# A change to a kernel

A Trainium2 kernel in raw Bass. Each change is traced through the code before it is run; then its result is given, and at the end why.

## The kernel

This version passes the check below.

~~~python
from contextlib import ExitStack
import concourse.bass as bass
from concourse import mybir
P = 128
B = 32
HALVES = 2
W = HALVES * B
GATES = 3
WSCALE = 256.0
DT = 0.01
HALF = 0.5 * DT
EPS = 0.08
ALPHA = 0.7
BETA = 0.8
CLAMP = 20.0
X = HALF * EPS * BETA
GAM = DT * EPS / 6.0
PE_ = 1 + 2 * (1 - X) + 2 * (1 - X + X * X) + (1 - 2 * X + 2 * X**2 - 2 * X**3)
P_OF_P0 = 1.0 - GAM * PE_ * BETA
P_CONST = GAM * PE_ * ALPHA
P_OF_Q = [GAM * (1 - 2 * X + 2 * X**2 - 2 * X**3), GAM * (2 - 2 * X + 2 * X**2), GAM * (2 - 2 * X), GAM]
STEP = [HALF, HALF, DT, DT / 6.0]
BASE_OF_E = [0.0, -HALF * HALF * EPS, -DT * HALF * EPS * (1 - X), -DT * DT * EPS / 6 * (1 - X + X * X)]
BASE_OF_P0 = [-STEP[s] - BETA * BASE_OF_E[s] for s in range(4)]
BASE_CONST = [ALPHA * BASE_OF_E[s] for s in range(4)]
BASE_OF_Q = [
    [],
    [1 - HALF * HALF * EPS],
    [1 + DT * HALF * EPS * X, -DT * HALF * EPS],
    [-1 / 3 - DT * DT * EPS / 6 * X * X, 1 / 3 + DT * DT * EPS / 6 * X, 2 / 3 - DT * DT * EPS / 6],
]
SELF = [1 + HALF, HALF, DT, 1 / 3 + DT / 6]
def build(nc, x_in, cond_in, wih_in, whh_in, bih_in, bhh_in, coup_in, fbias_in, out):
    f32 = mybir.dt.float32
    f16 = mybir.dt.float16
    ALU = mybir.AluOpType
    ACT = mybir.ActivationFunctionType
    T = x_in.shape[1]
    N3 = wih_in.shape[2]
    ND = coup_in.shape[2]
    ctx = ExitStack()
    with ctx:
        def sb(name, shape, dt=f32):
            return ctx.enter_context(nc.sbuf_tensor(name, shape, dt))
        def pb(name):
            return ctx.enter_context(nc.psum_tensor(name, [P, 512], f32))
        def sem(name):
            return ctx.enter_context(nc.semaphore(name))
        x = sb("x", [P, T * W])
        xb = sb("xb", [P, T * W])
        xhl = sb("xhl", [P, T * 2 * W], f16)
        outb = sb("outb", [P, T * W])
        wih = sb("wih", [P, 2, N3])
        whh = sb("whh", [P, 2, N3])
        coup = sb("coup", [P, 2, ND])
        fbias = sb("fbias", [P, 2])
        brow = sb("brow", [P, N3])
        wih1, wih2 = sb("wih1", [P, 2, N3], f16), sb("wih2", [P, 2, N3], f16)
        whh1, whh2 = sb("whh1", [P, 2, N3], f16), sb("whh2", [P, 2, N3], f16)
        cp1, cp2 = sb("cp1", [P, 2, ND], f16), sb("cp2", [P, 2, ND], f16)
        bsp = sb("bsp", [P, N3], f16)
        pick_both, pick_ih, pick_hh = sb("pick_both", [P, B], f16), sb("pick_ih", [P, B], f16), sb("pick_hh", [P, B], f16)
        h, h1, h2 = sb("h", [P, W]), sb("h1", [P, W], f16), sb("h2", [P, W], f16)
        tr, tz, z, n = sb("tr", [P, W]), sb("tz", [P, W]), sb("z", [P, W]), sb("n", [P, W])
        rh, npre, dhn, zd = sb("rh", [P, W]), sb("npre", [P, W]), sb("dhn", [P, W]), sb("zd", [P, W])
        drive = sb("drive", [P, W])
        qraw = sb("qraw", [P, W])
        q = [sb(f"q{s}", [P, W]) for s in range(4)]
        p0, praw = sb("p0", [P, W]), sb("praw", [P, W])
        t32, t1, t2 = sb("t32", [P, W]), sb("t1", [P, W], f16), sb("t2", [P, W], f16)
        sq, cub, rest = sb("sq", [P, W]), sb("cub", [P, W]), sb("rest", [P, W])
        sdrive = [sb(f"sdrive{s}", [P, W]) for s in range(4)]
        sp0 = [sb(f"sp0_{s}", [P, W]) for s in range(4)]
        base = [[sb(f"base{s}_{r}", [P, W]) for r in range(s + 1)] for s in range(4)]
        base0p = sb("base0p", [P, W])
        pq = [sb(f"pq{r}", [P, W]) for r in range(3)]
        pacc0 = sb("pacc0", [P, W])
        pacc = [sb(f"pacc_{r}", [P, W]) for r in range(3)]
        ps_c, ps_r, ps_z, ps_h, ps_i = pb("ps_c"), pb("ps_r"), pb("ps_z"), pb("ps_h"), pb("ps_i")
        ld_x, ld_wih, ld_whh, ld_coup, ld_b, ld_state, ld_fb = (sem(k) for k in (
            "ld_x", "ld_wih", "ld_whh", "ld_coup", "ld_b", "ld_state", "ld_fb"))
        brow_zero, picks, picks0 = sem("brow_zero"), sem("picks"), sem("picks0")
        hi_x, hi_wih, hi_whh, hi_coup, hi_b, hi_h = (sem(k) for k in ("hi_x", "hi_wih", "hi_whh", "hi_coup", "hi_b", "hi_h"))
        lo_x, lo_wih, lo_whh, lo_coup, lo_b, lo_h = (sem(k) for k in ("lo_x", "lo_wih", "lo_whh", "lo_coup", "lo_b", "lo_h"))
        xb_ready = sem("xb_ready")
        g_rz, g_h, g_r, g_rh, g_np, g_n, g_d, g_z, g_zd, g_hn, g_h1, g_dr = (
            sem("g0_" + k) for k in ("rz", "h", "r", "rh", "np", "n", "d", "z", "zd", "hn", "h1", "dr"))
        rh_ready, h2_ready, qraw_ready, p0_ready, x1_ready, base0p_ready = (
            sem(k) for k in ("rh_ready", "h2_ready", "qraw_ready", "p0_ready", "x1_ready", "base0p_ready"))
        sdrive_ready = sem("sdrive_ready")
        tr_ready, z_ready, tz_ready, zs_ready, m_ready, npre_ready, n_ready, dhn_ready, zd_ready, h_ready = (
            sem(k) for k in ("tr_ready", "z_ready", "tz_ready", "zs_ready", "m_ready", "npre_ready", "n_ready", "dhn_ready",
                             "zd_ready", "h_ready"))
        h1_ready, drive_ready, sdrive0_ready = sem("h1_ready"), sem("drive_ready"), sem("sdrive0_ready")
        q_ready = [sem(f"q_ready{s}") for s in range(4)]
        t1_ready = [sem(f"t1_ready{s}") for s in range(4)]
        t32_ready = [sem(f"t32_ready{s}") for s in range(4)]
        t2_ready = [sem(f"t2_ready{s}") for s in range(4)]
        c_ready = [sem(f"c_ready{s}") for s in range(4)]
        sq_ready = [sem(f"sq_ready{s}") for s in range(4)]
        cub_ready = [sem(f"cub_ready{s}") for s in range(4)]
        rest_ready = [sem(f"rest_ready{s}") for s in range(4)]
        sp0_ready = sem("sp0_ready")
        base_ready = [[sem(f"base_ready{s}_{r}") for r in range(s + 1)] for s in range(4)]
        pq_ready = [sem(f"pq_ready{r}") for r in range(3)]
        pacc_ready = [sem(f"pacc_ready{r}") for r in range(3)]
        praw_ready = sem("praw_ready")
        out_ready, stored = sem("out_ready"), sem("stored")
        def wait(eng, s, value):
            if not isinstance(value, int) or value > 0:
                eng.wait_ge(s, value)
        def at(t, width):
            return bass.ds(t * width, width)
        def loop(eng, body):
            body(1)
            with eng.Fori(2, T - 1) as i:
                body(i)
            body(T - 1, last_gru=True)
            body(T, last=True)
        block = ctx.enter_context(nc.Block())
        @block.sync
        def _(sp):
            for t in (h, qraw, p0):
                sp.dma_start(t[:, :], cond_in).then_inc(ld_state, 16)
            sp.dma_start(wih[:, :, :], wih_in).then_inc(ld_wih, 16)
            sp.dma_start(x[:, :], x_in.rearrange("p t w -> p (t w)")).then_inc(ld_x, 16)
            sp.dma_start(coup[:, :, :], coup_in).then_inc(ld_coup, 16)
            def body(k):
                sp.wait_ge(out_ready, k)
                sp.dma_start(out[bass.ds(k - 1, 1), :, :].rearrange("o p w -> p (o w)"), outb[:, at(k - 1, W)]).then_inc(stored, 16)
            with sp.Fori(1, T + 1) as k:
                body(k)
            sp.wait_ge(stored, 16 * T)
        @block.gpsimd
        def _(pool):
            pool.memset(brow[:, :], 0.0).then_inc(brow_zero, 1)
            pool.memset(pick_both[:, :], 1.0).then_inc(picks, 1)
            pool.memset(pick_ih[:, :], 0.0).then_inc(picks0, 1)
            pool.memset(pick_hh[:, :], 0.0).then_inc(picks0, 1)
            pool.wait_ge(picks0, 2)
            for r in (0, 64):
                pool.memset(pick_ih[r : r + 32, :], 1.0).then_inc(picks, 1)
                pool.memset(pick_hh[r + 32 : r + 64, :], 1.0).then_inc(picks, 1)
            pool.wait_ge(picks, 5)
            pool.wait_ge(ld_x, 16)
            pool.wait_ge(ld_fb, 16)
            xv = x[:, :].rearrange("p (t k b) -> p t k b", k=HALVES, b=B)
            xbv = xb[:, :].rearrange("p (t k b) -> p t k b", k=HALVES, b=B)
            for k in range(HALVES):
                pool.tensor_scalar(xbv[:, :, k, :], xv[:, :, k, :], fbias[:, k : k + 1], None, ALU.add).then_inc(xb_ready, 1)
            pool.wait_ge(g_n, 1)
            pool.tensor_tensor(dhn[:, :], h[:, :], n[:, :], ALU.subtract).then_inc(g_d, 1)
            pool.wait_ge(g_d, 1)
            pool.wait_ge(g_z, 1)
            pool.tensor_tensor(zd[:, :], z[:, :], dhn[:, :], ALU.mult).then_inc(g_zd, 1)
            pool.wait_ge(g_zd, 1)
            pool.tensor_tensor(h[:, :], n[:, :], zd[:, :], ALU.add).then_inc(g_hn, 1)
            pool.wait_ge(g_hn, 1)
            pool.wait_ge(xb_ready, 2)
            pool.tensor_tensor(drive[:, :], xb[:, 0:W], h[:, :], ALU.add).then_inc(g_dr, 1)
            pool.wait_ge(g_h1, 1)
            pool.tensor_tensor(h2[:, :], h[:, :], h1[:, :], ALU.subtract).then_inc(h2_ready, 1)
            def body(i, last_gru=False, last=False):
                first = isinstance(i, int) and i == 1
                pool.wait_ge(sp0_ready, i)
                for s in range(1, 4):
                    pool.tensor_tensor(base[s][0][:, :], sp0[s][:, :], sdrive[s][:, :], ALU.add).then_inc(base_ready[s][0], 1)
                pool.wait_ge(pq_ready[0], i)
                pool.tensor_tensor(outb[:, at(i - 1, W)], x[:, at(i - 1, W)], h[:, :], ALU.add).then_inc(x1_ready, 1)
                if not first:
                    prev = outb[:, at(i - 2, W)]
                    pool.wait_ge(x1_ready, i - 1)
                    pool.tensor_tensor(prev, prev, q[0][:, :], ALU.add).then_inc(out_ready, 1)
                if not last:
                    pool.tensor_tensor(pacc[0][:, :], pacc0[:, :], pq[0][:, :], ALU.add).then_inc(pacc_ready[0], 1)
                    pool.wait_ge(pacc_ready[0], i)
                    pool.wait_ge(pq_ready[1], i)
                    pool.tensor_tensor(pacc[1][:, :], pacc[0][:, :], pq[1][:, :], ALU.add).then_inc(pacc_ready[1], 1)
                    pool.wait_ge(n_ready, i)
                    pool.tensor_tensor(dhn[:, :], h[:, :], n[:, :], ALU.subtract).then_inc(dhn_ready, 1)
                    pool.wait_ge(dhn_ready, i)
                    pool.tensor_tensor(zd[:, :], z[:, :], dhn[:, :], ALU.mult).then_inc(zd_ready, 1)
                    pool.wait_ge(zd_ready, i)
                    pool.tensor_tensor(h[:, :], n[:, :], zd[:, :], ALU.add).then_inc(h_ready, 1)
                    pool.wait_ge(h_ready, i)
                    pool.tensor_tensor(drive[:, :], xb[:, at(i, W)], h[:, :], ALU.add).then_inc(drive_ready, 1)
                    if not last_gru:
                        pool.wait_ge(h1_ready, i)
                        pool.tensor_tensor(h2[:, :], h[:, :], h1[:, :], ALU.subtract).then_inc(h2_ready, 1)
                    pool.wait_ge(pacc_ready[1], i)
                    pool.wait_ge(pq_ready[2], i)
                    pool.tensor_tensor(pacc[2][:, :], pacc[1][:, :], pq[2][:, :], ALU.add).then_inc(pacc_ready[2], 1)
            loop(pool, body)
            pool.wait_ge(q_ready[0], T + 1)
            pool.wait_ge(x1_ready, T)
            pool.tensor_tensor(outb[:, at(T - 1, W)], outb[:, at(T - 1, W)], q[0][:, :], ALU.add).then_inc(out_ready, 1)
        @block.tensor
        def _(pe):
            r_cols, z_cols, n_cols = 0, HALVES, 2 * HALVES
            def mm(ps, half, w, k, tile, mov, start):
                return pe.matmul(ps[:, half * B : (half + 1) * B], w[:, k, tile * P : (tile + 1) * P], mov,
                                 start=start, stop=True, skip_group_check=True)
            def x_part(ps, first_tile, t, pick):
                for half in range(HALVES):
                    tile = first_tile + half
                    pe.matmul(ps[:, half * B : (half + 1) * B], bsp[:, tile * P : (tile + 1) * P], pick[:, :],
                              start=half == 0, stop=True, skip_group_check=True)
                    for k in range(2):
                        xk = [xhl[:, bass.ds(t * 2 * W + part * W + k * B, B)] for part in range(2)]
                        mm(ps, half, wih1, k, tile, xk[0], False)
                        mm(ps, half, wih2, k, tile, xk[0], False)
                        last = mm(ps, half, wih1, k, tile, xk[1], False)
                return last
            def hn_bias():
                for half in range(HALVES):
                    tile = n_cols + half
                    last = pe.matmul(ps_h[:, half * B : (half + 1) * B], bsp[:, tile * P : (tile + 1) * P], pick_hh[:, :],
                                     start=half == 0, stop=True, skip_group_check=True)
                return last
            def h_part(ps, first_tile):
                for half in range(HALVES):
                    tile = first_tile + half
                    for k in range(2):
                        mm(ps, half, whh1, k, tile, h1[:, k * B : (k + 1) * B], False)
                        mm(ps, half, whh2, k, tile, h1[:, k * B : (k + 1) * B], False)
                        last = mm(ps, half, whh1, k, tile, h2[:, k * B : (k + 1) * B], False)
                return last
            pe.wait_ge(picks, 5)
            pe.wait_ge(lo_b, 1)
            pe.wait_ge(lo_x, 1)
            pe.wait_ge(lo_wih, 1)
            x_part(ps_r, r_cols, 0, pick_both)
            x_part(ps_i, n_cols, 0, pick_ih)
            x_part(ps_z, z_cols, 0, pick_both)
            hn_bias()
            pe.wait_ge(lo_whh, 1)
            pe.wait_ge(lo_h, 1)
            h_part(ps_r, r_cols)
            h_part(ps_z, z_cols).then_inc(g_rz, 1)
            h_part(ps_h, n_cols).then_inc(g_h, 1)
            pe.wait_ge(g_z, 1)
            x_part(ps_r, r_cols, 1, pick_both)
            x_part(ps_z, z_cols, 1, pick_both)
            pe.wait_ge(g_np, 1)
            x_part(ps_i, n_cols, 1, pick_ih)
            hn_bias()
            pe.wait_ge(h2_ready, 1)
            h_part(ps_r, r_cols)
            h_part(ps_h, n_cols).then_inc(rh_ready, 1)
            def coupling_hi():
                for half in range(HALVES):
                    for k in range(2):
                        tk = t1[:, k * B : (k + 1) * B]
                        mm(ps_c, half, cp1, k, half, tk, half == 0 and k == 0)
                        mm(ps_c, half, cp2, k, half, tk, False)
            def coupling_lo():
                for half in range(HALVES):
                    for k in range(2):
                        last = mm(ps_c, half, cp1, k, half, t2[:, k * B : (k + 1) * B], False)
                return last
            pe.wait_ge(lo_coup, 1)
            def body(i, last_gru=False, last=False):
                for s in range(4):
                    pe.wait_ge(t1_ready[s], i)
                    coupling_hi()
                    pe.wait_ge(t2_ready[s], i)
                    coupling_lo().then_inc(c_ready[s], 1)
                    if last:
                        continue
                    if s == 0:
                        h_part(ps_z, z_cols).then_inc(z_ready, 1)
                        if not last_gru:
                            pe.wait_ge(tr_ready, i)
                            x_part(ps_r, r_cols, i + 1, pick_both)
                    if s == 2 and not last_gru:
                        pe.wait_ge(npre_ready, i)
                        pe.wait_ge(tz_ready, i)
                        x_part(ps_i, n_cols, i + 1, pick_ih)
                        x_part(ps_z, z_cols, i + 1, pick_both)
                        hn_bias()
                    if s == 3 and not last_gru:
                        pe.wait_ge(h2_ready, i + 1)
                        h_part(ps_r, r_cols)
                        h_part(ps_h, n_cols).then_inc(rh_ready, 1)
            loop(pe, body)
        @block.scalar
        def _(act):
            act.dma_start(whh[:, :, :], whh_in).then_inc(ld_whh, 16)
            act.dma_start(fbias[:, :], fbias_in).then_inc(ld_fb, 16)
            act.wait_ge(brow_zero, 1)
            for r in (0, 64):
                act.dma_start(brow[r : r + 1, :], bih_in).then_inc(ld_b, 16)
                act.dma_start(brow[r + 32 : r + 33, :], bhh_in).then_inc(ld_b, 16)
            def affine(out_, in_, scale, shift=0.0):
                return act.activation(out_, in_, ACT.Copy, scale=scale, bias=shift)
            act.wait_ge(ld_state, 48)
            affine(h1[:, :], h[:, :], 1.0).then_inc(hi_h, 1)
            act.wait_ge(ld_b, 64)
            affine(bsp[:, :], brow[:, :], WSCALE).then_inc(hi_b, 1)
            act.wait_ge(ld_wih, 16)
            affine(wih1[:, :, :], wih[:, :, :], WSCALE).then_inc(hi_wih, 1)
            act.wait_ge(ld_x, 16)
            xv = x[:, :].rearrange("p (t w) -> p t w", w=W)
            xhlv = xhl[:, :].rearrange("p (t a w) -> p t a w", a=2, w=W)
            affine(xhlv[:, :, 0, :], xv, 1.0).then_inc(hi_x, 1)
            act.wait_ge(ld_whh, 16)
            affine(whh1[:, :, :], whh[:, :, :], WSCALE).then_inc(hi_whh, 1)
            act.wait_ge(ld_coup, 16)
            affine(cp1[:, :, :], coup[:, :, :], WSCALE).then_inc(hi_coup, 1)
            act.wait_ge(g_rz, 1)
            act.activation(tr[:, :], ps_r[:, 0:W], ACT.Tanh, scale=0.5 / WSCALE).then_inc(g_r, 1)
            act.activation(tz[:, :], ps_z[:, 0:W], ACT.Tanh, scale=0.5 / WSCALE).then_inc(g_r, 1)
            act.wait_ge(g_r, 2)
            affine(z[:, :], tz[:, :], 0.5, 0.5).then_inc(g_z, 1)
            act.wait_ge(g_np, 1)
            act.activation(n[:, :], npre[:, :], ACT.Tanh, scale=1.0 / WSCALE).then_inc(g_n, 1)
            act.wait_ge(g_hn, 1)
            affine(h1[:, :], h[:, :], 1.0).then_inc(g_h1, 1)
            act.wait_ge(g_dr, 1)
            for s in range(4):
                affine(sdrive[s][:, :], drive[:, :], STEP[s], BASE_CONST[s]).then_inc(sdrive_ready, 1)
            def body(i, last_gru=False, last=False):
                for s in range(4):
                    qs = qraw if s == 0 else q[s]
                    act.wait_ge(qraw_ready if s == 0 else q_ready[s], i)
                    act.activation(t1[:, :], qs[:, :], ACT.Tanh).then_inc(t1_ready[s], 1)
                    act.activation(t32[:, :], qs[:, :], ACT.Tanh).then_inc(t32_ready[s], 1)
                    if s == 0:
                        act.wait_ge(p0_ready, i)
                        for r in range(1, 4):
                            ins = affine(sp0[r][:, :], p0[:, :], BASE_OF_P0[r])
                        ins.then_inc(sp0_ready, 1)
                        if not last:
                            affine(pacc0[:, :], p0[:, :], P_OF_P0, P_CONST)
                        act.wait_ge(q_ready[0], i)
                        affine(pq[0][:, :], q[0][:, :], P_OF_Q[0]).then_inc(pq_ready[0], 1)
                        if not last:
                            act.wait_ge(rh_ready, i)
                            act.activation(tr[:, :], ps_r[:, 0:W], ACT.Tanh, scale=0.5 / WSCALE).then_inc(tr_ready, 1)
                    if last:
                        continue
                    if s == 1:
                        affine(pq[1][:, :], q[1][:, :], P_OF_Q[1]).then_inc(pq_ready[1], 1)
                        act.wait_ge(z_ready, i)
                        act.activation(tz[:, :], ps_z[:, 0:W], ACT.Tanh, scale=0.5 / WSCALE).then_inc(tz_ready, 1)
                        act.wait_ge(tz_ready, i)
                        affine(z[:, :], tz[:, :], 0.5, 0.5).then_inc(zs_ready, 1)
                        act.wait_ge(npre_ready, i)
                        act.activation(n[:, :], npre[:, :], ACT.Tanh, scale=1.0 / WSCALE).then_inc(n_ready, 1)
                    if s == 2:
                        affine(pq[2][:, :], q[2][:, :], P_OF_Q[2]).then_inc(pq_ready[2], 1)
                        if not last_gru:
                            act.wait_ge(h_ready, i)
                            affine(h1[:, :], h[:, :], 1.0).then_inc(h1_ready, 1)
                    if s == 3:
                        act.wait_ge(drive_ready, i)
                        affine(sdrive[0][:, :], drive[:, :], STEP[0], BASE_CONST[0]).then_inc(sdrive0_ready, 1)
                        for r in range(1, 4):
                            affine(sdrive[r][:, :], drive[:, :], STEP[r], BASE_CONST[r])
            loop(act, body)
        @block.vector
        def _(dve):
            def stt(out_, in0, scalar, in1, op0=ALU.mult, op1=ALU.add):
                return dve.scalar_tensor_tensor(out_, in0, scalar, in1, op0, op1)
            def clip(out_, in_):
                return dve.tensor_scalar(out_, in_, CLAMP, -CLAMP, ALU.min, ALU.max)
            def base_of_p0():
                return stt(base0p[:, :], p0[:, :], BASE_OF_P0[0], sdrive[0][:, :])
            dve.wait_ge(hi_h, 1)
            dve.tensor_tensor(h2[:, :], h[:, :], h1[:, :], ALU.subtract).then_inc(lo_h, 1)
            dve.wait_ge(hi_b, 1)
            stt(bsp[64:128, :], brow[64:128, :], WSCALE, bsp[64:128, :], op1=ALU.subtract).then_inc(lo_b, 1)
            dve.wait_ge(hi_wih, 1)
            stt(wih2[:, :, :], wih[:, :, :], WSCALE, wih1[:, :, :], op1=ALU.subtract).then_inc(lo_wih, 1)
            dve.wait_ge(hi_x, 1)
            xv = x[:, :].rearrange("p (t w) -> p t w", w=W)
            xhlv = xhl[:, :].rearrange("p (t a w) -> p t a w", a=2, w=W)
            dve.tensor_tensor(xhlv[:, :, 1, :], xv, xhlv[:, :, 0, :], ALU.subtract).then_inc(lo_x, 1)
            dve.wait_ge(hi_whh, 1)
            stt(whh2[:, :, :], whh[:, :, :], WSCALE, whh1[:, :, :], op1=ALU.subtract).then_inc(lo_whh, 1)
            dve.wait_ge(hi_coup, 1)
            stt(cp2[:, :, :], coup[:, :, :], WSCALE, cp1[:, :, :], op1=ALU.subtract).then_inc(lo_coup, 1)
            dve.wait_ge(g_h, 1)
            dve.wait_ge(g_r, 2)
            stt(rh[:, :], tr[:, :], 1.0, ps_h[:, 0:W], ALU.add, ALU.mult).then_inc(g_rh, 1)
            dve.wait_ge(g_rh, 1)
            stt(npre[:, :], rh[:, :], 0.5, ps_i[:, 0:W]).then_inc(g_np, 1)
            dve.wait_ge(ld_state, 48)
            dve.tensor_copy(q[0][:, :], qraw[:, :]).then_inc(qraw_ready, 1)
            dve.tensor_copy(praw[:, :], p0[:, :]).then_inc(p0_ready, 1)
            dve.wait_ge(sdrive_ready, 4)
            base_of_p0().then_inc(base0p_ready, 1)
            def base_term(s, r, i):
                dve.wait_ge(base_ready[s][r], i)
                return stt(base[s][r + 1][:, :], q[r][:, :], BASE_OF_Q[s][r], base[s][r][:, :]).then_inc(base_ready[s][r + 1], 1)
            def tanh_rest(s, i):
                dve.wait_ge(t32_ready[s], i)
                dve.tensor_tensor(t2[:, :], t32[:, :], t1[:, :], ALU.subtract).then_inc(t2_ready[s], 1)
            def advance(s, i, dst, ready):
                dve.wait_ge(rest_ready[s], i)
                dve.wait_ge(c_ready[s], i)
                stt(dst[:, :], ps_c[:, 0:W], STEP[s] / WSCALE, rest[:, :]).then_inc(ready, 1)
            def body(i, last_gru=False, last=False):
                first = isinstance(i, int) and i == 1
                dve.wait_ge(qraw_ready, i)
                if first:
                    dve.tensor_copy(q[0][:, :], qraw[:, :]).then_inc(q_ready[0], 1)
                else:
                    clip(q[0][:, :], qraw[:, :]).then_inc(q_ready[0], 1)
                dve.tensor_tensor(sq[:, :], qraw[:, :], qraw[:, :], ALU.mult).then_inc(sq_ready[0], 1)
                dve.wait_ge(q_ready[0], i)
                dve.wait_ge(base0p_ready, i)
                stt(base[0][0][:, :], q[0][:, :], SELF[0], base0p[:, :]).then_inc(base_ready[0][0], 1)
                dve.wait_ge(sq_ready[0], i)
                if first:
                    dve.tensor_tensor(cub[:, :], sq[:, :], q[0][:, :], ALU.mult).then_inc(cub_ready[0], 1)
                else:
                    stt(cub[:, :], sq[:, :], CLAMP * CLAMP, q[0][:, :], ALU.min, ALU.mult).then_inc(cub_ready[0], 1)
                tanh_rest(0, i)
                dve.wait_ge(cub_ready[0], i)
                dve.wait_ge(base_ready[0][0], i)
                stt(rest[:, :], cub[:, :], -STEP[0] / 3, base[0][0][:, :]).then_inc(rest_ready[0], 1)
                base_term(1, 0, i)
                advance(0, i, q[1], q_ready[1])
                for s in range(1, 4):
                    if s == 2:
                        base_term(3, 0, i)
                    if s == 3:
                        base_term(3, 2, i)
                    dve.wait_ge(q_ready[s], i)
                    stt(sq[:, :], q[s][:, :], STEP[s] / 3, q[s][:, :], ALU.mult, ALU.mult).then_inc(sq_ready[s], 1)
                    if s == 1 and not last:
                        dve.wait_ge(tr_ready, i)
                        stt(rh[:, :], tr[:, :], 1.0, ps_h[:, 0:W], ALU.add, ALU.mult).then_inc(m_ready, 1)
                    if s == 2:
                        base_term(2, 1, i)
                    if s == 3 and not last:
                        dve.wait_ge(pacc_ready[2], i)
                        stt(praw[:, :], q[3][:, :], P_OF_Q[3], pacc[2][:, :]).then_inc(praw_ready, 1)
                    dve.wait_ge(sq_ready[s], i)
                    stt(cub[:, :], sq[:, :], SELF[s], q[s][:, :], ALU.subtract, ALU.mult).then_inc(cub_ready[s], 1)
                    tanh_rest(s, i)
                    dve.wait_ge(cub_ready[s], i)
                    dve.wait_ge(base_ready[s][s], i)
                    dve.tensor_tensor(rest[:, :], base[s][s][:, :], cub[:, :], ALU.subtract).then_inc(rest_ready[s], 1)
                    if s == 1:
                        if not last:
                            dve.wait_ge(m_ready, i)
                            stt(npre[:, :], rh[:, :], 0.5, ps_i[:, 0:W]).then_inc(npre_ready, 1)
                        base_term(2, 0, i)
                    if s == 2:
                        base_term(3, 1, i)
                    if s == 3 and not last:
                        dve.wait_ge(praw_ready, i)
                        clip(p0[:, :], praw[:, :]).then_inc(p0_ready, 1)
                    if s < 3:
                        advance(s, i, q[s + 1], q_ready[s + 1])
                    else:
                        advance(s, i, qraw, qraw_ready)
                if not last:
                    dve.wait_ge(p0_ready, i + 1)
                    dve.wait_ge(sdrive0_ready, i)
                    base_of_p0().then_inc(base0p_ready, 1)
            loop(dve, body)
            dve.wait_ge(qraw_ready, T + 1)
            dve.wait_ge(out_ready, T - 1)
            clip(q[0][:, :], qraw[:, :]).then_inc(q_ready[0], 1)
def kernel(x, cond_2048, L0_cond_W_ih, L0_cond_W_hh, L0_cond_b_ih, L0_cond_b_hh, L1_cond_coupling, L1_cond_bias):
    import concourse.bacc as bacc
    import numpy as np
    from concourse.bass_utils import run_bass_kernel_spmd
    def features_first(a):
        a = np.asarray(a)
        return np.ascontiguousarray(np.moveaxis(a.reshape(HALVES, P, *a.shape[1:]), 0, 1))
    x, cond = np.asarray(x), np.asarray(cond_2048)
    nb, T, D = x.shape
    xt = features_first(x.transpose(2, 1, 0))
    arrays = {
        "x": np.ascontiguousarray(xt.transpose(0, 2, 1, 3)).reshape(P, T, W),
        "cond": features_first(cond.T).reshape(P, W),
        "wih": features_first(L0_cond_W_ih),
        "whh": features_first(L0_cond_W_hh),
        "bih": np.asarray(L0_cond_b_ih).reshape(1, -1),
        "bhh": np.asarray(L0_cond_b_hh).reshape(1, -1),
        "coup": features_first(np.asarray(L1_cond_coupling).T),
        "fbias": features_first(L1_cond_bias).reshape(P, HALVES),
    }
    nc = bacc.Bacc("TRN2", target_bir_lowering=False, num_devices=1)
    args = [nc.dram_tensor(k + "_dram", a.shape, mybir.dt.from_np(a.dtype), kind="ExternalInput").ap() for k, a in arrays.items()]
    out = nc.dram_tensor("out_dram", (T, P, W), mybir.dt.from_np(np.dtype("float32")), kind="ExternalOutput").ap()
    build(nc, *args, out)
    got = run_bass_kernel_spmd(nc, [{k + "_dram": a for k, a in arrays.items()}], core_ids=[0]).results[0]["out_dram"]
    return np.ascontiguousarray(np.asarray(got).reshape(T, P, HALVES, nb).transpose(3, 0, 2, 1)).reshape(nb, T, D)
~~~

## The check

Each version is built for the chip and then run in the instruction-level simulator with its race detector on. The run must end, and the outputs must be finite and agree with the reference within bounds. A version can fail by a data race, a semaphore race, a deadlock, NaN or inf, wrong values, a read of memory that it has not written, or a refusal by the build. The simulator fills memory that was never written with NaN and refuses most reads of bytes that still belong to an earlier tile. The race detector takes semaphore waits and drains, with what follows from them, as order. Queue order serves between TensorE's matmuls and transposes, except in the row-tile case below; on another engine it does not order a compute instruction's write after an earlier compute instruction's read, whatever the distance. It also counts as data races, when nothing orders them, two engines on one PSUM bank and 32-partition quadrant, reads included; two matmuls from different row tiles of one tiling mode into one bank and quadrant; and two Pool instructions in which different Q7 cores both read or both write the same 16 partitions, the cores being counted from each operand's start partition. A wait on an engine's compute instruction covers its earlier compute instructions. Most reads of SBUF or PSUM bytes last written under another tensor's name are refused, padding included.

## Change 1, to the kernel above

~~~diff
--- before.py
+++ after.py
@@ -20,16 +20,19 @@
 P_CONST = GAM * PE_ * ALPHA
 P_OF_Q = [GAM * (1 - 2 * X + 2 * X**2 - 2 * X**3), GAM * (2 - 2 * X + 2 * X**2), GAM * (2 - 2 * X), GAM]
 STEP = [HALF, HALF, DT, DT / 6.0]
+UNIT = [WSCALE / s for s in STEP]
+SHIFT = [0.0, 1.0, 1.0, 2.0 / 3.0]
 BASE_OF_E = [0.0, -HALF * HALF * EPS, -DT * HALF * EPS * (1 - X), -DT * DT * EPS / 6 * (1 - X + X * X)]
-BASE_OF_P0 = [-STEP[s] - BETA * BASE_OF_E[s] for s in range(4)]
-BASE_CONST = [ALPHA * BASE_OF_E[s] for s in range(4)]
+BASE_OF_P0 = [UNIT[s] * (-STEP[s] - BETA * BASE_OF_E[s]) for s in range(4)]
+BASE_CONST = [UNIT[s] * ALPHA * BASE_OF_E[s] for s in range(4)]
 BASE_OF_Q = [
     [],
-    [1 - HALF * HALF * EPS],
-    [1 + DT * HALF * EPS * X, -DT * HALF * EPS],
-    [-1 / 3 - DT * DT * EPS / 6 * X * X, 1 / 3 + DT * DT * EPS / 6 * X, 2 / 3 - DT * DT * EPS / 6],
+    [UNIT[1] * (1 - HALF * HALF * EPS)],
+    [UNIT[2] * (1 + DT * HALF * EPS * X), UNIT[2] * -DT * HALF * EPS],
+    [UNIT[3] * (-1 / 3 - DT * DT * EPS / 6 * X * X), UNIT[3] * (1 / 3 + DT * DT * EPS / 6 * X),
+     UNIT[3] * (2 / 3 - DT * DT * EPS / 6)],
 ]
-SELF = [1 + HALF, HALF, DT, 1 / 3 + DT / 6]
+SELF = [1 + HALF, SHIFT[1] + HALF, SHIFT[2] + DT, SHIFT[3] + 1 / 3 + DT / 6]
 def build(nc, x_in, cond_in, wih_in, whh_in, bih_in, bhh_in, coup_in, fbias_in, out):
     f32 = mybir.dt.float32
     f16 = mybir.dt.float16
@@ -67,16 +70,16 @@
         qraw = sb("qraw", [P, W])
         q = [sb(f"q{s}", [P, W]) for s in range(4)]
         p0, praw = sb("p0", [P, W]), sb("praw", [P, W])
-        t32, t1, t2 = sb("t32", [P, W]), sb("t1", [P, W], f16), sb("t2", [P, W], f16)
+        t1, t2 = sb("t1", [P, W], f16), sb("t2", [P, W], f16)
         sq, cub, rest = sb("sq", [P, W]), sb("cub", [P, W]), sb("rest", [P, W])
-        sdrive = [sb(f"sdrive{s}", [P, W]) for s in range(4)]
+        sdrive, selfq = sb("sdrive", [P, W]), sb("selfq", [P, W])
         sp0 = [sb(f"sp0_{s}", [P, W]) for s in range(4)]
         base = [[sb(f"base{s}_{r}", [P, W]) for r in range(s + 1)] for s in range(4)]
-        base0p = sb("base0p", [P, W])
         pq = [sb(f"pq{r}", [P, W]) for r in range(3)]
         pacc0 = sb("pacc0", [P, W])
         pacc = [sb(f"pacc_{r}", [P, W]) for r in range(3)]
         ps_c, ps_r, ps_z, ps_h, ps_i = pb("ps_c"), pb("ps_r"), pb("ps_z"), pb("ps_h"), pb("ps_i")
+        t32, q_act = pb("t32")[:, 0:W], pb("q_act")[:, 0:W]
         ld_x, ld_wih, ld_whh, ld_coup, ld_b, ld_state, ld_fb = (sem(k) for k in (
             "ld_x", "ld_wih", "ld_whh", "ld_coup", "ld_b", "ld_state", "ld_fb"))
         brow_zero, picks, picks0 = sem("brow_zero"), sem("picks"), sem("picks0")
@@ -85,9 +88,12 @@
         xb_ready = sem("xb_ready")
         g_rz, g_h, g_r, g_rh, g_np, g_n, g_d, g_z, g_zd, g_hn, g_h1, g_dr = (
             sem("g0_" + k) for k in ("rz", "h", "r", "rh", "np", "n", "d", "z", "zd", "hn", "h1", "dr"))
-        rh_ready, h2_ready, qraw_ready, p0_ready, x1_ready, base0p_ready = (
-            sem(k) for k in ("rh_ready", "h2_ready", "qraw_ready", "p0_ready", "x1_ready", "base0p_ready"))
+        rh_ready, h2_ready, qraw_ready, p0_ready, x1_ready, seed0_ready = (
+            sem(k) for k in ("rh_ready", "h2_ready", "qraw_ready", "p0_ready", "x1_ready", "seed0_ready"))
         sdrive_ready = sem("sdrive_ready")
+        qact_ready = [sem(f"qact_ready{s}") for s in range(4)]
+        seed_ready = [seed0_ready] + [sem(f"seed_ready{s}") for s in range(1, 4)]
+        selfq_ready, ps_c_open = sem("selfq_ready"), sem("ps_c_open")
         tr_ready, z_ready, tz_ready, zs_ready, m_ready, npre_ready, n_ready, dhn_ready, zd_ready, h_ready = (
             sem(k) for k in ("tr_ready", "z_ready", "tz_ready", "zs_ready", "m_ready", "npre_ready", "n_ready", "dhn_ready",
                              "zd_ready", "h_ready"))
@@ -99,8 +105,8 @@
         c_ready = [sem(f"c_ready{s}") for s in range(4)]
         sq_ready = [sem(f"sq_ready{s}") for s in range(4)]
         cub_ready = [sem(f"cub_ready{s}") for s in range(4)]
-        rest_ready = [sem(f"rest_ready{s}") for s in range(4)]
-        sp0_ready = sem("sp0_ready")
+        rest_ready = sem("rest_ready")
+        sp0_ready = [sem(f"sp0_ready{s}") for s in range(4)]
         base_ready = [[sem(f"base_ready{s}_{r}") for r in range(s + 1)] for s in range(4)]
         pq_ready = [sem(f"pq_ready{r}") for r in range(3)]
         pacc_ready = [sem(f"pacc_ready{r}") for r in range(3)]
@@ -113,7 +119,7 @@
             return bass.ds(t * width, width)
         def loop(eng, body):
             body(1)
-            with eng.Fori(2, T - 1) as i:
+            for i in range(2, T - 1):
                 body(i)
             body(T - 1, last_gru=True)
             body(T, last=True)
@@ -162,9 +168,9 @@
             pool.tensor_tensor(h2[:, :], h[:, :], h1[:, :], ALU.subtract).then_inc(h2_ready, 1)
             def body(i, last_gru=False, last=False):
                 first = isinstance(i, int) and i == 1
-                pool.wait_ge(sp0_ready, i)
                 for s in range(1, 4):
-                    pool.tensor_tensor(base[s][0][:, :], sp0[s][:, :], sdrive[s][:, :], ALU.add).then_inc(base_ready[s][0], 1)
+                    pool.wait_ge(sp0_ready[s], i)
+                    pool.tensor_tensor(base[s][0][:, :], sp0[s][:, :], sdrive[:, :], ALU.add).then_inc(base_ready[s][0], 1)
                 pool.wait_ge(pq_ready[0], i)
                 pool.tensor_tensor(outb[:, at(i - 1, W)], x[:, at(i - 1, W)], h[:, :], ALU.add).then_inc(x1_ready, 1)
                 if not first:
@@ -180,6 +186,9 @@
                     pool.tensor_tensor(dhn[:, :], h[:, :], n[:, :], ALU.subtract).then_inc(dhn_ready, 1)
                     pool.wait_ge(dhn_ready, i)
                     pool.tensor_tensor(zd[:, :], z[:, :], dhn[:, :], ALU.mult).then_inc(zd_ready, 1)
+                    pool.wait_ge(pacc_ready[1], i)
+                    pool.wait_ge(pq_ready[2], i)
+                    pool.tensor_tensor(pacc[2][:, :], pacc[1][:, :], pq[2][:, :], ALU.add).then_inc(pacc_ready[2], 1)
                     pool.wait_ge(zd_ready, i)
                     pool.tensor_tensor(h[:, :], n[:, :], zd[:, :], ALU.add).then_inc(h_ready, 1)
                     pool.wait_ge(h_ready, i)
@@ -187,9 +196,6 @@
                     if not last_gru:
                         pool.wait_ge(h1_ready, i)
                         pool.tensor_tensor(h2[:, :], h[:, :], h1[:, :], ALU.subtract).then_inc(h2_ready, 1)
-                    pool.wait_ge(pacc_ready[1], i)
-                    pool.wait_ge(pq_ready[2], i)
-                    pool.tensor_tensor(pacc[2][:, :], pacc[1][:, :], pq[2][:, :], ALU.add).then_inc(pacc_ready[2], 1)
             loop(pool, body)
             pool.wait_ge(q_ready[0], T + 1)
             pool.wait_ge(x1_ready, T)
@@ -227,6 +233,9 @@
                 return last
             pe.wait_ge(picks, 5)
             pe.wait_ge(lo_b, 1)
+            pe.matmul(ps_c[:, 0:B], bsp[:, 0:P], pick_both[:, :], start=True, stop=True, skip_group_check=True)
+            pe.matmul(ps_c[:, B:W], bsp[:, 0:P], pick_both[:, :], start=False, stop=True,
+                      skip_group_check=True).then_inc(ps_c_open, 1)
             pe.wait_ge(lo_x, 1)
             pe.wait_ge(lo_wih, 1)
             x_part(ps_r, r_cols, 0, pick_both)
@@ -251,7 +260,7 @@
                 for half in range(HALVES):
                     for k in range(2):
                         tk = t1[:, k * B : (k + 1) * B]
-                        mm(ps_c, half, cp1, k, half, tk, half == 0 and k == 0)
+                        mm(ps_c, half, cp1, k, half, tk, False)
                         mm(ps_c, half, cp2, k, half, tk, False)
             def coupling_lo():
                 for half in range(HALVES):
@@ -261,6 +270,7 @@
             pe.wait_ge(lo_coup, 1)
             def body(i, last_gru=False, last=False):
                 for s in range(4):
+                    pe.wait_ge(seed_ready[s], i)
                     pe.wait_ge(t1_ready[s], i)
                     coupling_hi()
                     pe.wait_ge(t2_ready[s], i)
@@ -317,29 +327,29 @@
             act.wait_ge(g_hn, 1)
             affine(h1[:, :], h[:, :], 1.0).then_inc(g_h1, 1)
             act.wait_ge(g_dr, 1)
-            for s in range(4):
-                affine(sdrive[s][:, :], drive[:, :], STEP[s], BASE_CONST[s]).then_inc(sdrive_ready, 1)
+            affine(sdrive[:, :], drive[:, :], WSCALE).then_inc(sdrive_ready, 1)
             def body(i, last_gru=False, last=False):
                 for s in range(4):
-                    qs = qraw if s == 0 else q[s]
-                    act.wait_ge(qraw_ready if s == 0 else q_ready[s], i)
-                    act.activation(t1[:, :], qs[:, :], ACT.Tanh).then_inc(t1_ready[s], 1)
-                    act.activation(t32[:, :], qs[:, :], ACT.Tanh).then_inc(t32_ready[s], 1)
+                    act.wait_ge(qact_ready[s], i)
+                    act.activation(t1[:, :], q_act, ACT.Tanh).then_inc(t1_ready[s], 1)
+                    act.activation(t32, q_act, ACT.Tanh).then_inc(t32_ready[s], 1)
+                    act.activation(sq[:, :], q_act, ACT.Square, scale=(STEP[s] / 3) ** 0.5).then_inc(sq_ready[s], 1)
                     if s == 0:
-                        act.wait_ge(p0_ready, i)
-                        for r in range(1, 4):
-                            ins = affine(sp0[r][:, :], p0[:, :], BASE_OF_P0[r])
-                        ins.then_inc(sp0_ready, 1)
-                        if not last:
-                            affine(pacc0[:, :], p0[:, :], P_OF_P0, P_CONST)
-                        act.wait_ge(q_ready[0], i)
-                        affine(pq[0][:, :], q[0][:, :], P_OF_Q[0]).then_inc(pq_ready[0], 1)
                         if not last:
                             act.wait_ge(rh_ready, i)
                             act.activation(tr[:, :], ps_r[:, 0:W], ACT.Tanh, scale=0.5 / WSCALE).then_inc(tr_ready, 1)
+                        act.wait_ge(q_ready[0], i)
+                        affine(selfq[:, :], q[0][:, :], SELF[0]).then_inc(selfq_ready, 1)
+                        act.wait_ge(p0_ready, i)
+                        for r in range(1, 4):
+                            affine(sp0[r][:, :], p0[:, :], BASE_OF_P0[r], BASE_CONST[r]).then_inc(sp0_ready[r], 1)
+                        if not last:
+                            affine(pacc0[:, :], p0[:, :], P_OF_P0, P_CONST)
+                        affine(pq[0][:, :], q[0][:, :], P_OF_Q[0]).then_inc(pq_ready[0], 1)
                     if last:
                         continue
                     if s == 1:
+                        act.wait_ge(q_ready[1], i)
                         affine(pq[1][:, :], q[1][:, :], P_OF_Q[1]).then_inc(pq_ready[1], 1)
                         act.wait_ge(z_ready, i)
                         act.activation(tz[:, :], ps_z[:, 0:W], ACT.Tanh, scale=0.5 / WSCALE).then_inc(tz_ready, 1)
@@ -348,15 +358,14 @@
                         act.wait_ge(npre_ready, i)
                         act.activation(n[:, :], npre[:, :], ACT.Tanh, scale=1.0 / WSCALE).then_inc(n_ready, 1)
                     if s == 2:
+                        act.wait_ge(q_ready[2], i)
                         affine(pq[2][:, :], q[2][:, :], P_OF_Q[2]).then_inc(pq_ready[2], 1)
+                    if s == 3:
                         if not last_gru:
                             act.wait_ge(h_ready, i)
                             affine(h1[:, :], h[:, :], 1.0).then_inc(h1_ready, 1)
-                    if s == 3:
                         act.wait_ge(drive_ready, i)
-                        affine(sdrive[0][:, :], drive[:, :], STEP[0], BASE_CONST[0]).then_inc(sdrive0_ready, 1)
-                        for r in range(1, 4):
-                            affine(sdrive[r][:, :], drive[:, :], STEP[r], BASE_CONST[r])
+                        affine(sdrive[:, :], drive[:, :], WSCALE).then_inc(sdrive0_ready, 1)
             loop(act, body)
         @block.vector
         def _(dve):
@@ -364,8 +373,8 @@
                 return dve.scalar_tensor_tensor(out_, in0, scalar, in1, op0, op1)
             def clip(out_, in_):
                 return dve.tensor_scalar(out_, in_, CLAMP, -CLAMP, ALU.min, ALU.max)
-            def base_of_p0():
-                return stt(base0p[:, :], p0[:, :], BASE_OF_P0[0], sdrive[0][:, :])
+            def seed_0():
+                return stt(ps_c[:, 0:W], p0[:, :], BASE_OF_P0[0], sdrive[:, :])
             dve.wait_ge(hi_h, 1)
             dve.tensor_tensor(h2[:, :], h[:, :], h1[:, :], ALU.subtract).then_inc(lo_h, 1)
             dve.wait_ge(hi_b, 1)
@@ -386,20 +395,42 @@
             dve.wait_ge(g_rh, 1)
             stt(npre[:, :], rh[:, :], 0.5, ps_i[:, 0:W]).then_inc(g_np, 1)
             dve.wait_ge(ld_state, 48)
+            dve.tensor_copy(q_act, qraw[:, :]).then_inc(qact_ready[0], 1)
             dve.tensor_copy(q[0][:, :], qraw[:, :]).then_inc(qraw_ready, 1)
             dve.tensor_copy(praw[:, :], p0[:, :]).then_inc(p0_ready, 1)
-            dve.wait_ge(sdrive_ready, 4)
-            base_of_p0().then_inc(base0p_ready, 1)
+            dve.wait_ge(sdrive_ready, 1)
+            dve.wait_ge(ps_c_open, 1)
+            seed_0().then_inc(seed0_ready, 1)
             def base_term(s, r, i):
                 dve.wait_ge(base_ready[s][r], i)
                 return stt(base[s][r + 1][:, :], q[r][:, :], BASE_OF_Q[s][r], base[s][r][:, :]).then_inc(base_ready[s][r + 1], 1)
             def tanh_rest(s, i):
                 dve.wait_ge(t32_ready[s], i)
                 dve.tensor_tensor(t2[:, :], t32[:, :], t1[:, :], ALU.subtract).then_inc(t2_ready[s], 1)
-            def advance(s, i, dst, ready):
-                dve.wait_ge(rest_ready[s], i)
-                dve.wait_ge(c_ready[s], i)
-                stt(dst[:, :], ps_c[:, 0:W], STEP[s] / WSCALE, rest[:, :]).then_inc(ready, 1)
+            def advance(s, i, dst, dst_ready, act_ready):
+                if s == 0:
+                    dve.wait_ge(rest_ready, i)
+                    dve.wait_ge(c_ready[s], i)
+                else:
+                    dve.wait_ge(c_ready[s], i)
+                    dve.wait_ge(cub_ready[s], i)
+                own, op = (rest, ALU.add) if s == 0 else (cub, ALU.subtract)
+                stt(q_act, ps_c[:, 0:W], STEP[s] / WSCALE, own[:, :], op1=op).then_inc(act_ready, 1)
+                stt(dst[:, :], ps_c[:, 0:W], STEP[s] / WSCALE, own[:, :], op1=op).then_inc(dst_ready, 1)
+            def cube(s, i, first=False):
+                dve.wait_ge(q_ready[s], i)
+                dve.wait_ge(sq_ready[s], i)
+                if s > 0:
+                    ins = stt(cub[:, :], sq[:, :], SELF[s], q[s][:, :], ALU.subtract, ALU.mult)
+                elif first:
+                    ins = dve.tensor_tensor(cub[:, :], sq[:, :], q[0][:, :], ALU.mult)
+                else:
+                    ins = stt(cub[:, :], sq[:, :], STEP[0] / 3 * CLAMP * CLAMP, q[0][:, :], ALU.min, ALU.mult)
+                ins.then_inc(cub_ready[s], 1)
+            def seed(s, i):
+                dve.wait_ge(q_ready[s], i)
+                dve.wait_ge(base_ready[s][s], i)
+                stt(ps_c[:, 0:W], q[s][:, :], -SHIFT[s] * UNIT[s], base[s][s][:, :]).then_inc(seed_ready[s], 1)
             def body(i, last_gru=False, last=False):
                 first = isinstance(i, int) and i == 1
                 dve.wait_ge(qraw_ready, i)
@@ -407,60 +438,45 @@
                     dve.tensor_copy(q[0][:, :], qraw[:, :]).then_inc(q_ready[0], 1)
                 else:
                     clip(q[0][:, :], qraw[:, :]).then_inc(q_ready[0], 1)
-                dve.tensor_tensor(sq[:, :], qraw[:, :], qraw[:, :], ALU.mult).then_inc(sq_ready[0], 1)
-                dve.wait_ge(q_ready[0], i)
-                dve.wait_ge(base0p_ready, i)
-                stt(base[0][0][:, :], q[0][:, :], SELF[0], base0p[:, :]).then_inc(base_ready[0][0], 1)
-                dve.wait_ge(sq_ready[0], i)
-                if first:
-                    dve.tensor_tensor(cub[:, :], sq[:, :], q[0][:, :], ALU.mult).then_inc(cub_ready[0], 1)
-                else:
-                    stt(cub[:, :], sq[:, :], CLAMP * CLAMP, q[0][:, :], ALU.min, ALU.mult).then_inc(cub_ready[0], 1)
                 tanh_rest(0, i)
+                cube(0, i, first)
+                if not last:
+                    dve.wait_ge(tr_ready, i)
+                    stt(rh[:, :], tr[:, :], 1.0, ps_h[:, 0:W], ALU.add, ALU.mult).then_inc(m_ready, 1)
                 dve.wait_ge(cub_ready[0], i)
-                dve.wait_ge(base_ready[0][0], i)
-                stt(rest[:, :], cub[:, :], -STEP[0] / 3, base[0][0][:, :]).then_inc(rest_ready[0], 1)
+                dve.wait_ge(selfq_ready, i)
+                dve.tensor_tensor(rest[:, :], selfq[:, :], cub[:, :], ALU.subtract).then_inc(rest_ready, 1)
+                advance(0, i, q[1], q_ready[1], qact_ready[1])
                 base_term(1, 0, i)
-                advance(0, i, q[1], q_ready[1])
-                for s in range(1, 4):
-                    if s == 2:
-                        base_term(3, 0, i)
-                    if s == 3:
-                        base_term(3, 2, i)
-                    dve.wait_ge(q_ready[s], i)
-                    stt(sq[:, :], q[s][:, :], STEP[s] / 3, q[s][:, :], ALU.mult, ALU.mult).then_inc(sq_ready[s], 1)
-                    if s == 1 and not last:
-                        dve.wait_ge(tr_ready, i)
-                        stt(rh[:, :], tr[:, :], 1.0, ps_h[:, 0:W], ALU.add, ALU.mult).then_inc(m_ready, 1)
-                    if s == 2:
-                        base_term(2, 1, i)
-                    if s == 3 and not last:
-                        dve.wait_ge(pacc_ready[2], i)
-                        stt(praw[:, :], q[3][:, :], P_OF_Q[3], pacc[2][:, :]).then_inc(praw_ready, 1)
-                    dve.wait_ge(sq_ready[s], i)
-                    stt(cub[:, :], sq[:, :], SELF[s], q[s][:, :], ALU.subtract, ALU.mult).then_inc(cub_ready[s], 1)
-                    tanh_rest(s, i)
-                    dve.wait_ge(cub_ready[s], i)
-                    dve.wait_ge(base_ready[s][s], i)
-                    dve.tensor_tensor(rest[:, :], base[s][s][:, :], cub[:, :], ALU.subtract).then_inc(rest_ready[s], 1)
-                    if s == 1:
-                        if not last:
-                            dve.wait_ge(m_ready, i)
-                            stt(npre[:, :], rh[:, :], 0.5, ps_i[:, 0:W]).then_inc(npre_ready, 1)
-                        base_term(2, 0, i)
-                    if s == 2:
-                        base_term(3, 1, i)
-                    if s == 3 and not last:
-                        dve.wait_ge(praw_ready, i)
-                        clip(p0[:, :], praw[:, :]).then_inc(p0_ready, 1)
-                    if s < 3:
-                        advance(s, i, q[s + 1], q_ready[s + 1])
-                    else:
-                        advance(s, i, qraw, qraw_ready)
+                seed(1, i)
+                tanh_rest(1, i)
+                cube(1, i)
                 if not last:
+                    dve.wait_ge(m_ready, i)
+                    stt(npre[:, :], rh[:, :], 0.5, ps_i[:, 0:W]).then_inc(npre_ready, 1)
+                base_term(2, 0, i)
+                advance(1, i, q[2], q_ready[2], qact_ready[2])
+                base_term(2, 1, i)
+                seed(2, i)
+                tanh_rest(2, i)
+                cube(2, i)
+                base_term(3, 0, i)
+                advance(2, i, q[3], q_ready[3], qact_ready[3])
+                base_term(3, 1, i)
+                base_term(3, 2, i)
+                seed(3, i)
+                tanh_rest(3, i)
+                cube(3, i)
+                if not last:
+                    dve.wait_ge(pacc_ready[2], i)
+                    stt(praw[:, :], q[3][:, :], P_OF_Q[3], pacc[2][:, :]).then_inc(praw_ready, 1)
+                advance(3, i, qraw, qraw_ready, qact_ready[0])
+                if not last:
+                    dve.wait_ge(praw_ready, i)
+                    clip(p0[:, :], praw[:, :]).then_inc(p0_ready, 1)
                     dve.wait_ge(p0_ready, i + 1)
                     dve.wait_ge(sdrive0_ready, i)
-                    base_of_p0().then_inc(base0p_ready, 1)
+                    seed_0().then_inc(seed0_ready, 1)
             loop(dve, body)
             dve.wait_ge(qraw_ready, T + 1)
             dve.wait_ge(out_ready, T - 1)
~~~

### Trace

1. The diff, in order.
- Constants: `UNIT`, `SHIFT`; the base coefficients are scaled by `UNIT`; `SELF[1..3]` gain `SHIFT`.
- Buffers: SBUF `t32`, `base0p` and four `sdrive` tensors go; one `sdrive` and `selfq` come; PSUM banks `t32` and `q_act` are added.
- Semaphores: `qact_ready`, `seed_ready`, `selfq_ready`, `ps_c_open` are new; `rest_ready` is single; `sp0_ready` is per stage.
- `loop`: `Fori` becomes a Python range.
- Pool: bases wait per stage; `pacc[2]` moves ahead of `h`.
- PE: two opening matmuls on `ps_c`; coupling never uses start; waits on `seed_ready[s]`.
- ACT: reads `q_act`, writes PSUM `t32`, produces `sq` by Square, `selfq`, one `sdrive`; the `h1` copy moves to s=3.
- DVE: seeds `ps_c`, `advance` writes twice, the stage order is rewritten.

2. Space and operand rules. PSUM tensors are 5 + 2 = 7 of one 2 KiB bank each, against 8. SBUF shrinks. `t32` and `q_act` are fp32, so the 4-byte PSUM write rule holds. Each DVE instruction has at most one PSUM input: `tanh_rest` pairs PSUM `t32` with SBUF `t1`; `advance` pairs `ps_c` with `rest` or `cub`; `seed` reads SBUF only. Pool touches neither new bank. Semaphores come to roughly 116, under the 256 on the core, of which some are reserved.

3. Does the DVE seed survive the first matmul? The Trainium skill's PSUM page states that DVE writes leave the written-bits alone and that a matmul without the start flag adds only where the bit is set. The opening matmul on `ps_c[:, 0:B]` with `start=True` clears the bank's bits and sets columns 0..31; the second, `start=False` on 32..63, overwrites and sets those. All later `ps_c` matmuls pass False, so nothing clears bits again and every seed is accumulated on. The opening operands `bsp` and `pick_both` are complete after `lo_b` and `picks` 5. The bank's opening data is finite and is replaced by `seed_0`, which waits `ps_c_open`.

4. `ps_c` order between engines. For i=1: `seed_0` increments `seed0_ready` to 1; PE waits 1, runs `coupling_hi`, then lo, then `c_ready[0]`; DVE `advance(0)` waits it and reads twice; `seed(1)` waits `q_ready[1]`, set by the second read. Could `seed(1)` overwrite before the first read ended? The wait covers earlier DVE instructions. At the end of i, `seed_0` waits `p0_ready` i+1, whose clip follows `advance(3)`. At i=T, `seed0_ready` is 1 + (T-1) = T, as PE asks.

5. `q_act` bank. ACT reads it three times per stage (`t1`, `t32`, `sq`). May DVE write the next value while Square still reads? `cube(s)` waits `sq_ready[s]`, the last reader, before `advance(s)`. In the other direction ACT waits `qact_ready[s+1]`. The first value comes from the preamble copy after `ld_state` 48, so `qact_ready[0]` is 1 at body 1.

6. `t32`, `t1`, `t2`, `sq`. ACT rewrites them at s+1 only after `qact_ready[s+1]`; DVE by then has issued `tanh_rest(s)` and `cube(s)` and passed `c_ready[s]`, so the PE reads of `t1`/`t2` are finished too. The DVE write of `t2` is likewise behind `c_ready` of the previous stage.

7. The single `sdrive`. Readers in iteration i: Pool for three bases, DVE `seed_0` one iteration earlier. ACT rewrites at s=3 after `drive_ready` i, a Pool instruction after the bases, and after `qact_ready[3]`, which follows `seed_0` on DVE. Pool's next reads wait `sp0_ready[s]` i+1, incremented by ACT after the rewrite. `drive` itself is rewritten by Pool only after those same waits.

8. `sp0`, `p0`, `pacc`. ACT rewrites `sp0` after `drive_ready` of the previous trip. DVE's `clip(p0)` follows `pacc_ready[2]`, behind Pool's wait on `pq_ready[0]`, which ACT increments after its last `p0` read. `pacc[1]` is overwritten next trip after `h_ready`, whose instruction now follows `pacc[2]`. `pacc[2]` is rewritten after `sp0_ready`, hence after `p0_ready` i, whose clip waited `praw_ready`.

9. `q` buffers. Next-trip clip of `q[0]` waits `qraw_ready`; Pool's output add on `q[0]` precedes `pacc[2]`, which DVE awaited. `q[1]`, `q[2]` have ACT readers `pq`, covered by `pacc_ready[2]`. The final clip waits `out_ready` T-1. `cub` is rewritten after `q_ready[s]`, or after `qraw_ready` at s=0; `rest` and `selfq` are behind those same chains. `qraw` is overwritten after `q_ready[0]`, its last DVE reader.

10. Moved `h1`. ACT at s=3 waits `h_ready` i; PE's `ps_z` part, the last reader of the old `h1`, ended before `z_ready`, which ACT awaited at s=1. Pool's `h2` waits `h1_ready`. ACT rewriting `tz` is ordered through n to `h_ready`.

11. Deadlock, middle trip. ACT s=0 waits `rh_ready` i before `selfq`; PE gave it at the end of i-1 after `h2`, which needs only `h1` of ACT's earlier s=3. DVE waits `tr_ready`, then `selfq_ready`: both follow. PE s=1 waits `seed_ready[1]`, needing `base_ready[1][0]` from Pool and `sp0_ready[1]` from ACT s=0. Pool stalls on `n_ready` (ACT s=1, after `npre`), then on `pq_ready[2]` (ACT s=2, after `advance(1)`); neither needs `pacc[2]` or `h`. ACT's `h_ready` wait comes after the s=3 `sq`, and DVE waits `pacc_ready[2]` only in s=3. PE issues `c_ready[3]` before waiting `h2_ready`. At T-1 `h1`/`h2` are skipped on all engines together, and trip T needs no `rh`. No cycle appears.

12. Semaphore ownership. Each loop semaphore has one incrementing engine and monotone counts: `sq_ready` belongs to ACT, `seed_ready` and `qact_ready` to DVE.

13. Arithmetic. s=0: `ps_c` times STEP/WSCALE gives STEP(drive - p0 + coupling), plus SELF·q minus (STEP/3)·min(q², 400)·q. Square with scale sqrt(STEP/3) gives (STEP/3)q². s>0: the seed gives base - SHIFT·q, and `cub` holds (sq - SELF)·q with SHIFT added back, so the shifts cancel. `BASE_CONST` moved into `sp0`, scaled by `UNIT`; `sdrive` = WSCALE·drive equals UNIT·STEP·drive. s=3: UNIT is about 153600, but fp32 error stays relative, and the shift makes the seed a small difference. Values agree.

14. Weighing. The riskiest access is the DVE seed write on `ps_c` between PE groups and before accumulation; `c_ready[s]`, `q_ready[s]`, `seed_ready[s]` and the opening matmuls close it. The unrolled length depends on an unseen T. The forecast is a pass.

Verdict before the run: it passes the check (chance of passing: 86 in 100).

### Result

The version passed the check.

## Why change 1 passed

A near version failed with a data race:

~~~text
PsumBankConflict: PSUM bank conflict (core 0): DVE WRITE(q_act) and the earlier Activation READ(q_act) both use PSUM bank 6, partitions 0-31, and nothing orders them: the earlier instruction is Activation instruction #32 and engine DVE is only synchronized with Activation instructions through #31.
Prior Instruction I-5618 : ACT Activation out=[dt.float32@pq1_set:[[64, 128], [1, 64]]] in=[dt.float32@q_act_set:[[512, 128], [1, 64]], 0, 0.00026658136064, 0] func=ActivationFunctionType.Copy  update:S[pq_ready1]++1
[cut]
~~~

From that version to this one:

~~~diff
--- before.py
+++ after.py
@@ -350,5 +350,6 @@
                         continue
                     if s == 1:
-                        affine(pq[1][:, :], q_act, P_OF_Q[1]).then_inc(pq_ready[1], 1)
+                        act.wait_ge(q_ready[1], i)
+                        affine(pq[1][:, :], q[1][:, :], P_OF_Q[1]).then_inc(pq_ready[1], 1)
                         act.wait_ge(z_ready, i)
                         act.activation(tz[:, :], ps_z[:, 0:W], ACT.Tanh, scale=0.5 / WSCALE).then_inc(tz_ready, 1)
@@ -358,5 +359,6 @@
                         act.activation(n[:, :], npre[:, :], ACT.Tanh, scale=1.0 / WSCALE).then_inc(n_ready, 1)
                     if s == 2:
-                        affine(pq[2][:, :], q_act, P_OF_Q[2]).then_inc(pq_ready[2], 1)
+                        act.wait_ge(q_ready[2], i)
+                        affine(pq[2][:, :], q[2][:, :], P_OF_Q[2]).then_inc(pq_ready[2], 1)
                     if s == 3:
                         if not last_gru:
~~~

The weak spot is the new PSUM tensor `q_act`. DVE writes it once in the preamble and then in `advance`, and ACT reads it three times per stage, so each DVE write must be ordered after the last ACT read of that stage.

That last read is the Square that increments `sq_ready[s]`. `cube(s)` issues `dve.wait_ge(sq_ready[s], i)` before `advance(s)`, and a wait on an ACT compute instruction covers the earlier ACT compute ones, the two Tanh reads included.

The near version had one more reader behind Square in each of stages 1 and 2; at stage 1 it is `affine(pq[1][:, :], q_act, P_OF_Q[1])`. The message names this pair: ACT instruction #32, a Copy writing `pq1`, reads bank 6, DVE writes `q_act`, nothing orders the two, and DVE is synchronized only through #31, the s=1 Square, which stands just before that Copy in the code. Nothing DVE waits on before `advance(1)` follows `pq_ready[1]`.

In the passing version that affine reads SBUF `q[1]` behind `act.wait_ge(q_ready[1], i)`. That wait is needed because `q[1]` is written by the second `stt` of `advance`, after the one that raises `qact_ready`. The next write of `q[1]` is ordered through `pq_ready[1]`, Pool's sums and `pacc_ready[2]`.

The rule is the checker's: two engines on one bank and quadrant need an order. The Trainium skill's PSUM page also calls such an overlap a collision.

The trace in hindsight. The forecast was right. Step 5 decided it: it asked whether DVE could write `q_act` while Square still reads and closed that with `sq_ready[s]`, "the last reader". That holds only because `pq[1]` and `pq[2]` read `q[1]` and `q[2]`, whose reuse step 9 closes through `pacc_ready[2]`. Step 14 ranked the `ps_c` seed as riskiest, while the near version broke on `q_act`.

Recounted: 116 semaphores, 7 PSUM banks, 153600 for `UNIT[3]`, T increments of `seed0_ready`. 

The pass settles step 3's doubt about accumulating on the seed, and step 11's about deadlock, for the simulator only; the chip is not run.

To carry over. When a change puts a value shared by two engines into a PSUM bank, list every reader on the other engine and check that the writer's wait covers the last one, by naming it or a later compute instruction of that engine; a reader placed after the awaited instruction is uncovered unless another wait covers it, though the data are only read.
